# Later wdec load and a new spread of the row sums in the second aggregation pass, and shifted weight splits in the last pass, of a two-layer GNN kernel

A Trainium2 kernel in raw Bass, reviewed for correctness before it was run.

## The reference

~~~python
import numpy as np
import jax
import jax.numpy as jnp
def _softmax(x, axis=-1):
    return jax.nn.softmax(x, axis=axis)
def _gelu(x):
    return jax.nn.gelu(x, approximate=True)
def _silu(x):
    return jax.nn.silu(x)
def _sigmoid(x):
    return jax.nn.sigmoid(x)
def _layernorm(x, axis=-1, eps=1e-05):
    m = jnp.mean(x, axis=axis, keepdims=True)
    v = jnp.var(x, axis=axis, keepdims=True)
    return (x - m) / jnp.sqrt(v + eps)
def _scatter_add(tgt, idx, src, axis=0):
    return tgt.at[idx].add(src)
def _segment_sum(src, seg, n):
    return jax.ops.segment_sum(src, seg, n)
kernel_name = 'mk_gnn_preln_d2_gnn_r8_d3d61d'
def setup_inputs(seed: int=0):
    np.random.seed(seed)
    _w = jnp.asarray
    def _rec_inputs():
        import jax
        import jax.numpy as jnp
        _gk = jax.random.key(seed)
        x = 0.5 + 0.2886 * jax.random.normal(jax.random.fold_in(_gk, 1), (1250, 1024), jnp.float32)
        src = jax.random.randint(jax.random.fold_in(_gk, 2), (20000,), 0, 1250, jnp.int32)
        dst = jax.random.randint(jax.random.fold_in(_gk, 3), (20000,), 0, 1250, jnp.int32)
        _o = jnp.argsort(dst, stable=True)
        src = src[_o]
        dst = dst[_o]
        edge_weight = jax.random.uniform(jax.random.fold_in(_gk, 12), (20000,), jnp.float32, 0.0, 0.999998)
        return (x, src, dst, edge_weight)
    x, src, dst, edge_weight = _rec_inputs()
    def _L0_gnn_setup():
        import jax, jax.numpy as jnp
        import numpy as np
        N_NODES = 6250
        N_EDGES = 100000
        IN_SIZE = 1024
        EMB = 500
        key = jax.random.key(seed)
        ks = jax.random.split(key, 9)
        x = jax.random.uniform(ks[0], (N_NODES, IN_SIZE), dtype=jnp.float32)
        edge_index = jax.random.randint(ks[1], (2, N_EDGES), 0, N_NODES, dtype=jnp.int32)
        edge_weight = jax.random.uniform(ks[2], (N_EDGES,), dtype=jnp.float32)
        s = 0.05
        wenc = jax.random.normal(ks[3], (EMB, IN_SIZE), dtype=jnp.float32) * s
        benc = jax.random.normal(ks[4], (EMB,), dtype=jnp.float32) * s
        wdec = jax.random.normal(ks[5], (IN_SIZE, EMB), dtype=jnp.float32) * s
        bdec = jax.random.normal(ks[6], (IN_SIZE,), dtype=jnp.float32) * s
        conv_weight = jax.random.normal(ks[7], (EMB, EMB), dtype=jnp.float32) * 0.1
        lin_weight = jax.random.normal(ks[8], (EMB, EMB), dtype=jnp.float32) * 0.1 + jnp.eye(EMB, dtype=jnp.float32)
        return {'x': x, 'edge_index': edge_index, 'edge_weight': edge_weight, 'wenc': wenc, 'benc': benc, 'wdec': wdec, 'bdec': bdec, 'conv_weight': conv_weight, 'lin_weight': lin_weight}
    _L0_gnn_all = _L0_gnn_setup()
    _L0_gnn_in = {k: v for k, v in _L0_gnn_all.items() if k in ('wenc', 'benc', 'wdec', 'bdec', 'conv_weight', 'lin_weight')}
    del _L0_gnn_all
    def _L1_gnn_setup():
        import jax, jax.numpy as jnp
        import numpy as np
        N = 2500
        E = 40000
        D_IN = 1024
        D_OUT = 1024
        key = jax.random.key(seed)
        k1, k2, k3, k4 = jax.random.split(key, 4)
        x = jax.random.normal(k1, (N, D_IN), dtype=jnp.float32)
        edge_index = jax.random.randint(k2, (2, E), 0, N, dtype=jnp.int64)
        W = jax.random.normal(k3, (D_OUT, D_IN), dtype=jnp.float32) * (1.0 / np.sqrt(D_IN))
        b = jax.random.normal(k4, (D_OUT,), dtype=jnp.float32) * 0.01
        return {'x': x, 'edge_index': edge_index, 'W': W, 'b': b}
    _L1_gnn_all = _L1_gnn_setup()
    _L1_gnn_in = {k: v for k, v in _L1_gnn_all.items() if k in ('W', 'b')}
    del _L1_gnn_all
    return {'x': x, 'src': src, 'dst': dst, 'edge_weight': edge_weight, 'L0_gnn_wenc': _L0_gnn_in['wenc'], 'L0_gnn_benc': _L0_gnn_in['benc'], 'L0_gnn_wdec': _L0_gnn_in['wdec'], 'L0_gnn_bdec': _L0_gnn_in['bdec'], 'L0_gnn_conv_weight': _L0_gnn_in['conv_weight'], 'L0_gnn_lin_weight': _L0_gnn_in['lin_weight'], 'L1_gnn_W': _L1_gnn_in['W'], 'L1_gnn_b': _L1_gnn_in['b']}
def reference(x, src, dst, edge_weight, L0_gnn_wenc, L0_gnn_benc, L0_gnn_wdec, L0_gnn_bdec, L0_gnn_conv_weight, L0_gnn_lin_weight, L1_gnn_W, L1_gnn_b):
    import jax
    import jax.numpy as jnp
    def _L0_gnn_ref(x, edge_index, edge_weight, wenc, benc, wdec, bdec, conv_weight, lin_weight):
        import jax, jax.numpy as jnp
        import numpy as np
        N_NODES = 6250
        N_EDGES = 100000
        IN_SIZE = 1024
        EMB = 500
        h = jax.nn.sigmoid(x @ wenc.T + benc)
        h2 = h @ conv_weight
        src, dst = (edge_index[0], edge_index[1])
        msgs = h2[src] * edge_weight[:, None]
        agg = jax.ops.segment_sum(msgs, dst, num_segments=x.shape[0])
        hout = agg + h @ lin_weight.T
        p = hout @ wdec.T + bdec
        return p
    def _L1_gnn_ref(x, edge_index, W, b):
        import jax, jax.numpy as jnp
        import numpy as np
        N = 2500
        E = 40000
        D_IN = 1024
        D_OUT = 1024
        num_nodes = x.shape[0]
        self_idx = jnp.arange(num_nodes, dtype=edge_index.dtype)
        ei = jnp.concatenate([edge_index, jnp.stack([self_idx, self_idx], axis=0)], axis=1)
        row, col = (ei[0], ei[1])
        h = jnp.einsum('nd,od->no', x, W) + b
        deg = jnp.zeros((num_nodes,), dtype=h.dtype).at[row].add(1.0)
        deg_inv_sqrt = deg ** (-0.5)
        norm = deg_inv_sqrt[row] * deg_inv_sqrt[col]
        msg = norm[:, None] * h[col]
        out = jax.ops.segment_sum(msg, row, num_segments=num_nodes)
        return out
    edge_index = jnp.stack([src, dst])
    h = jnp.maximum(_layernorm(x, axis=-1), 0.0)
    x = x + _L0_gnn_ref(h, edge_index, edge_weight, L0_gnn_wenc, L0_gnn_benc, L0_gnn_wdec, L0_gnn_bdec, L0_gnn_conv_weight, L0_gnn_lin_weight)
    h = jnp.maximum(_layernorm(x, axis=-1), 0.0)
    x = x + _L1_gnn_ref(h, edge_index, L1_gnn_W, L1_gnn_b)
    return x
_drawn_inputs = setup_inputs
def setup_inputs(seed=0):
    import zlib
    import numpy as np
    out = dict(_drawn_inputs(seed))
    spreads = {}
    factors = {'L0_gnn_benc': 2.943, 'L0_gnn_bdec': 8.0, 'L1_gnn_b': 64.0}
    for name, (base, spread) in spreads.items():
        noise = np.random.default_rng([zlib.crc32(name.encode()), seed]).standard_normal(out[name].shape)
        drawn = base * np.exp(spread * noise) if base else spread * noise
        out[name] = jnp.asarray(drawn.astype(out[name].dtype))
    for name, factor in factors.items():
        out[name] = (out[name] * factor).astype(out[name].dtype)
    return out
~~~

## The kernel before

This version failed with a data race:

~~~text
RaceCondition: Single-core race (core 0)
READ(cnt_87) without proper synchronization with prior op WRITE(wd_raw_178) that updates wd_in to 16, but this READ only waited on wd_in >= 0. The prior op is SDMA packets on HWDGE queue of SP (qSPDynamicHW) engines 0,1,2,3,4,5,6,7,8,9,10,11,12,13,14,15 (#80 on engine 0).
Prior Instruction I-367 :  SP DMACopy wait:S[flipped]>=160 out=[dt.float32@wd_raw_178_set:[[4096, 128], [1024, 4], [1, 1024]]] in=[dt.float32@wdec_set:[[1024, 128], [131072, 4], [1, 1024]]] queue=qSPDynamicHW mode=Copy oob_is_err=True cce_op=AluOpType.bypass single_packet=False ant_dge_precooked=True  update:S[wd_in]+=16
Current Instruction I-2495 : DVE TensorScalarPtr wait:S[loops_in]>=1 out=[dt.float16@weighted_146_set:[[1250, 128], [1, 1250]], dt.float32@csum_75_set:[[10, 128], [1, 1]]] in=[dt.float16@cnt_87_set:[[12800, 128], [1, 1250]], 1, dt.float32@dis_row_54_set:[[1280, 128], [1, 1250]]] op0=AluOpType.mult reverse0=False op1=AluOpType.mult reverse1=False apply_transpose=False is_tensor_scalar_addr=False is_scalar_tensor_tensor=True is_tensor_tensor_scan=False negate_second_output=False  update:S[rows_summed]++1
~~~

Parts that the change does not touch are left out, as marked.

~~~python
from contextlib import ExitStack
import concourse.bass as bass
from concourse import mybir
ALU = mybir.AluOpType
ACT = mybir.ActivationFunctionType
AX = mybir.AxisListType.X
F32 = mybir.dt.float32
F32R = mybir.dt.float32r
F16 = mybir.dt.float16
BF16 = mybir.dt.bfloat16
I32 = mybir.dt.int32
U32 = mybir.dt.uint32
NODES, D, F, EDGES = 1250, 1024, 500, 20000
P = 128
T = 10
KD = D // P
KF = 4
FP = KF * P
B = 2 * P
NB = 5
S = 500
NS = 3
W = 25
NW = NODES // W
WS = S // W
WC = W * T
SUB = 5
SD = W // SUB
KC = SD * T
ROWS = NODES // SD
EP = 125
RG = ROWS // EP
ALIGN = 16
ROW = 128
HC = EDGES // ALIGN // EP
CH = EDGES // EP
RING = 3
UNITS = 4
STG = 4
XBANKS = 6
LATE = 2
XRING = 6
WPARTS = 3
LAG = 2
SIGS = 4
FIRST = 6
AHEAD = 2
OPEN = 4.0
PAIR = 2
HSCALE = 1024.0
MAGIC = 12582912.0
EPS = 1e-5
KEY, SLO, W1, W2, W3 = range(5)
NODESP = P * T
HK = KD // 2
LEFTS = 4
ZCOLS = 2 * P * NB
PRODUCTS = (
# ... lines 59 to 66 left out
NP = len(PRODUCTS)
FINAL = {out: p for p, (_, _, out) in enumerate(PRODUCTS)}
CHAIN = {p: max([q for q in range(p) if PRODUCTS[q][1] == PRODUCTS[p][1]], default=None) for p in range(NP)}
LEFT_SUMS = {2: ((0, 0), (1, 0), (0, 0)), 4: ((0, 1), (0, 1), (0, 0)), 5: ((0, 0), (1, 1), (0, 0))}
RIGHTS = (
# ... lines 72 to 79 left out
NK = len(RIGHTS) - 2
RIGHT_AT = ((1, 2), (1, 13), (13, 14), (24, 24), (None, 25), (None, 34), (None, 36))
TRADES = ((0, 2), (1, None), (2, 3), (None, 4), (3, None), (4, 5), (None, 6))
# ... lines 83 to 90 left out
def schedule():
# ... lines 92 to 99 left out
    def mix(*lists):
        return [s for _, _, s in sorted(((j + 0.5) / len(l), i, s) for i, l in enumerate(lists) for j, s in enumerate(l))]
    cut_we = [("cut", "we", k) for k in range(KD)]
    cut_wc = [("cut", "wc", k) for k in range(KF)]
    cut_wl = [("cut", "wl", k) for k in range(KF)]
    opening = [("swl", 0, f) for f in range(KF)]
    t0 = turn(0)
    lo = [("lo", *s) for s in t0]
    steps = statistics(0)[:3] + [("starts",), ("idents",)] + statistics(0)[3:] + norms(0) + statistics(1)[:3] + cut_we[:1]
    steps += t0[:1] + statistics(1)[3:] + cut_we[1:2] + t0[1:2] + lo[:2] + cut_we[2:3] + t0[2:] + cut_we[3:4] + lo[2:]
    steps += cut_we[4:6] + norms(1)[:1] + cut_we[6:] + norms(1)[1:] + [("parts",)]
    dense = encoder(0)[:PAIR] + [("fields",)] + turn(1) + statistics(2) + norms(2) + encoder(0)[PAIR:] + [("edges",)]
    for b in range(1, NB):
        e = encoder(b)
        dense += e[:1] + (turn(b + 1) if b + 1 < NB else [])
        if b == NB - 2:
            dense += [("load", "wc")]
        if b + 2 < NB:
            dense += mix(e[1:], statistics(b + 2) + norms(b + 2))
        elif b + 1 < NB:
            dense += e[1:]
        else:
            dense += e[1:2] + mix(e[2:], cut_wc)
    dense += [("load", "wl")] + [("g", t) for t in range(4)] + mix(cut_wl, [("g", t) for t in range(4, T)]) + opening[:2]
    def due(w):
        return w + OPEN * (NW - w) / NW
    stream = [(0, ("hot", 0)), (0, ("hot", 1))]
    for w in range(NW):
        stream += [(due(w), ("win", w))]
        if w == WS + STG:
            stream += [(due(w), ("raw", 0))]
        if w + 2 < NW:
            stream += [(due(w), ("hot", w + 2))]
    begin = dense.index(("edges",)) + 1
    total, spent, late = sum(s[0] in ("e", "g", "swl") for s in dense[begin:]), 0, []
    for i, s in enumerate(dense + [("end",)]):
        while stream and i >= begin and (stream[0][0] * total <= spent * NW or s[0] == "end"):
            if stream[0][1] == ("hot", 0):
                steps += [("lo", *g) for g in late]
                late = []
            steps += [stream.pop(0)[1]]
            if len(late) > LAG:
                steps += [("lo", *late.pop(0))]
        if s[0] != "end":
            steps += [s]
            if i >= begin:
                spent += s[0] in ("e", "g", "swl")
        if s[0] in ("e", "g", "t", "edges"):
            late += [s]
        if len(late) > LAG:
            steps += [("lo", *late.pop(0))]
    steps += [("lo", *g) for g in late]
    steps += [("general",)]
    sums = list(range(T))
    for n in range(NS):
        if n:
            steps += [("swl", n, f) for f in range(KF)]
        units = [("unit", n, k) for k in range(T)]
        steps += units[:AHEAD] + (opening[2:] if n == 0 else [])
        for k in range(T):
            steps += units[k + AHEAD:k + AHEAD + 1]
            steps += [("sk", n, k)]
            if n == 0:
                steps += [("degree", k)] + ([("flip", k)] if k < T - 2 else [])
            if (n, k) == (1, 0):
                steps += [("degrees",), ("row",), ("flip", T - 2), ("flip", T - 1), ("load", "wd")]
            if n == 1 and k > 2:
                steps += [("rowsum", sums.pop(0)) for _ in range(2 - k % 2)]
            if n == NS - 1 and k % 2 == 0 and k // 2 < KF:
                steps += [("cut", "wd", k // 2)]
        if n + 1 < NS:
            steps += [("raw", n + 1)]
        steps += [("s", n)]
    for t in range(T):
        steps += [("p", t), ("stats1", t), ("roots1", t), ("norm1", t)]
        if t:
            steps += [("h1lo", t - 1)]
    steps += [("h1lo", T - 1), ("load", "w1")]
    steps += [("layer1",), ("bias",)]
    shares = [("share", t) for t in range(T)]
    products = [(p, b) for p in range(NP) for b in range(NB)]
    for b in range(NB):
        for f in range(KD):
            steps += [("z", b, f)]
            if b < 3 and f % 2:
                steps += shares[:1]
                shares = shares[1:]
            here = KD * b + f
            for i, (_, _, minus) in enumerate(RIGHTS):
                if minus and RIGHT_AT[i][0] == here:
                    steps += [("mix", i, k) for k in range(HK)]
            for i in range(len(RIGHTS)):
                if RIGHT_AT[i][1] == here:
                    steps += [("right", i, k) for k in range(HK)]
        steps += [("fold", b)]
        if b >= NB - LEFTS + 1:
            steps += [("left", *products[b - NB + LEFTS - 1])]
    steps += [("trade",)]
    for i, (p, b) in enumerate(products):
        steps += [("sum", *s) for s in products[i + LEFTS:i + LEFTS + 1] if s[0] in LEFT_SUMS]
        steps += [("left", *s) for s in products[i + LEFTS - 1:i + LEFTS]]
        steps += [("o", p, b)]
        if b == NB - 1 and p + 2 < NP:
            steps += [("fetch", p + 2)]
    return steps
def build(nc, x, edge_rows, heads_dst, nat_src, nat_dst, nat_w,
          wenc, benc, wdec, wconv, wlin, w1, b1, out):
    adj = nc.dram_tensor("adj_scratch", (P, NW, WC), F32).ap()
    rest = nc.dram_tensor("rest_scratch", (P, T, NODES), F16).ap()
    row = nc.dram_tensor("row_scratch", (T, P), F32).ap()
    kept = nc.dram_tensor("right_scratch", (NK, P, 2, HK, D // 2), F32).ap()
    STEPS = schedule()
    banks_of, before_in_bank, accs, frees, his, last, turns = {}, {}, {}, {}, {}, {}, {}
    def bank_for(g, first, n):
        i = turns.get((first, n), 0)
        turns[first, n] = i + 1
        banks_of[g] = first + i % n
        before_in_bank[g] = last.get(banks_of[g])
        last[banks_of[g]] = g
    dense = (0, XBANKS)
    for s in STEPS:
        if s[0] == "p":
            dense = (0, 8)
        if s[0] == "swl":
            bank_for(("s", s[1], s[2]), *dense)
        elif s[0] in ("t", "e", "g", "z", "edges"):
            bank_for(s, *dense)
        elif s[0] == "o":
            if CHAIN[s[1]] is None:
                bank_for(s, *dense)
            else:
                banks_of[s] = banks_of["o", CHAIN[s[1]], s[2]]
                last[banks_of[s]] = s
        elif s[0] == "p":
            for i in range(2):
                bank_for((*s, i), *dense)
        if s[0] in ("t", "e", "g", "z", "s", "p", "o", "edges"):
            parts = {"s": KF, "p": 2}.get(s[0])
            for g in [s] if parts is None else [(*s, i) for i in range(parts)]:
                accs[g] = len(accs)
                if s[0] != "z":
# ... lines 241 to 243 left out
    nth = {(p, b): p * NB + b for p in range(NP) for b in range(NB)}
    sums = {s: i + 1 for i, s in enumerate([s for s in STEPS if s[0] in ("fold", "sum")])}
    mixes = {s[1:]: i + 1 for i, s in enumerate([s for s in STEPS if s[0] == "mix"])}
    made = {p: i for i, (p, _, _) in enumerate(RIGHTS)}
    cuts = {s: i for i, s in enumerate([s for s in STEPS if s[0] == "cut"])}
    with ExitStack() as ctx:
        base = (nc.sbuf_base + 31) // 32 * 32
        def at(name, shape, dt, off):
            n = 1
            for s in shape[1:]:
                n *= s
            assert base + off + n * (2 if dt in (F16, BF16) else 4) <= nc.sbuf_usable_end, name
            return nc.alloc_sbuf_tensor_at(name, shape, dt, offset=base + off)
        def sem(name):
            return ctx.enter_context(nc.semaphore(name))
        top = [0]
        def small(name, shape, dt):
# ... lines 261 to 263 left out
            off = top[0]
            top[0] += (n * (2 if dt in (F16, BF16) else 4) + 31) // 32 * 32
            return at(name, shape, dt, off)
        kkey = small("kkey", [128, ROWS, 2], BF16)
# ... lines 268 to 303 left out
        R_HT = (top[0] + 31) // 32 * 32
        R_C = R_HT + 40000
        R_H0T = R_HT + 4 * KD * ZCOLS + 4 * 8192 + 1024
        R_STG = R_H0T + 32768
        R_RAW = R_STG + 4000 + SIGS * B * 4
        R_G = R_RAW + 20000
        R_OX = R_G + 40960
        R_X = R_OX + (RING * SUB * (256 + 8 * KC) + 31) // 32 * 32
        R_END = R_X + 4 * 4096
        assert R_C + 32768 <= R_H0T and base + R_END <= nc.sbuf_usable_end, (base + R_END, nc.sbuf_usable_end)
        hT = [at(f"hT{i}", [P, KF, NODES], F32R, R_HT + 20000 * i) for i in range(2)]
        cnt = at("cnt", [P, T, NODESP], F16, R_C)
# ... lines 316 to 320 left out
        we = [at(f"we{i}", [P, KD, F], F32R, R_G + 16000 * i) for i in range(2)]
        h0 = [at(f"h0_{i}", [P, D], F32, R_X + 4096 * i if i < 4 else R_G + 32768 + 4096 * (i - 4)) for i in range(XRING)]
        edges = at("edges", [EP, RG, 3, ROW], I32, R_RAW)
        er = [at(f"er{i}", [EP, RG, ROW], F32, R_RAW + 3072 + 1024 * i) for i in range(5)]
# ... lines 325 to 342 left out
        st = hT
        wd = [at("wd_hi", [P, KF, D], F32R, R_C + 16384), at("wd_lo", [P, KF, D], F32R, R_C)]
        x1_at = [4096 * i for i in range(4)] + [R_RAW - R_H0T + 3616 + 4096 * i for i in range(4)] + [R_RAW - R_H0T - 480, 16384]
        x1 = [at(f"x1_{t}", [P, D], F32, R_H0T + o) for t, o in enumerate(x1_at)]
# ... lines 347 to 358 left out
        left = [at(f"left{j}", [P, LEFTS, HK, P], F32R, left_at + 2048 * LEFTS * j) for j in range(2)]
        assert right_at + 32768 <= R_H0T and left_at + 4096 * LEFTS <= R_RAW - 480
        cut_of = {
            "we": (at("we_raw", [P, KD, F], F32, R_G + 16000), we),
            "wc": (at("wc_raw", [P, KF, F], F32, R_X + 8000), wc),
            "wl": (at("wl_raw", [P, KF, F], F32, R_H0T + 8000), wl),
            "wd": (at("wd_raw", [P, KF, D], F32, R_C), wd),
        }
        bank = [ctx.enter_context(nc.psum_tensor(f"bank{i}", [128, 512], F32)) for i in range(8)]
# ... lines 368 to 373 left out
        x_in = [sem(f"x_in{t}") for t in range(T)]
        cut_in = {n: sem(f"{n}_in") for n in ("wc", "wl", "wd")}
        we_in = [sem(f"we_in{i}") for i in range(2)]
        w1_in = [sem(f"w1_in{i}") for i in range(len(RIGHTS))]
# ... lines 378 to 386 left out
        right_ready = sem("right_ready")
        raw_in = [sem(f"raw_in{n}") for n in range(NS)]
        raw_again = sem("raw_again")
        xb_in = [sem(f"xb_in{t}") for t in range(T)]
# ... lines 391 to 415 left out
        cut_hi = sem("cut_hi")
        cut_ready = {n: sem(f"{n}_ready") for n in ("we", "wc", "wl", "wd")}
        sig_ready = sem("sig_ready")
        mv_ready = sem("mv_ready")
# ... lines 420 to 423 left out
        deg_parts = sem("deg_parts")
        deg_sums = sem("deg_sums")
        dsq_ready = sem("dsq_ready")
        rstd_ready = sem("rstd_ready")
# ... lines 428 to 438 left out
        row_in = sem("row_in")
        rows_summed = sem("rows_summed")
        rest_sums = sem("rest_sums")
        rest_summed = sem("rest_summed")
# ... lines 443 to 458 left out
        def read_done(eng, g):
            if g[0] == "z":
                eng.wait_ge(zs_ready, KD * g[1] + g[2] + 1)
            else:
                eng.wait_ge(bank_free, frees[g] + 1)
        def cut_done(eng, name, k):
# ... lines 465 to 470 left out
        def loaded(eng, name, k):
            eng.wait_ge(we_in[k * 2 // KD] if name == "we" else cut_in[name], 16)
        def side(b, place):
            t, h = place
# ... lines 475 to 482 left out
        def _(sp):
# ... lines 484 to 496 left out
            for s in STEPS:
# ... lines 498 to 501 left out
                elif s[0] == "general":
# ... lines 503 to 506 left out
                    with sp.If(m != 0):
                        for i, a in enumerate((nat_src, nat_dst)):
                            sp.dma_start(gen_i[i][:], a).then_inc(gen_in, 16)
                        sp.dma_start(gen[0][:], nat_w).then_inc(gen_in, 16)
                        sp.wait_ge(gen_out, 16 * 2 * NW)
                        sp.wait_ge(gen_deg, NW + 1)
                        sp.wait_ge(raw_in[0], 16)
                        load_raw(0, raw_again)
                    sp.wait_ge(stage_ready, NW)
                elif s[0] == "t" and s[2] == KD // 2 - 1:
                    acc_done(sp, s)
                    for t in range(2 * s[1] + XRING, min(2 * s[1] + XRING + 2, T)):
                        sp.dma_start(h0[t % XRING][0:tile_rows(t), :], rows(x, t)).then_inc(x_in[t], 16)
                elif s == ("load", "wc"):
                    acc_done(sp, ("t", NB - 1, KD // 2 - 1))
                    sp.dma_start(cut_of["wc"][0][:], wconv.rearrange("(k p) f -> p k f", p=P)).then_inc(cut_in["wc"], 16)
                elif s == ("load", "wl"):
                    acc_done(sp, ("e", NB - 1, KF - 1))
                    sp.dma_start(cut_of["wl"][0][:], wlin.rearrange("(k p) f -> p k f", p=P)).then_inc(cut_in["wl"], 16)
                elif s[:2] == ("load", "w1"):
                    def fourth(h):
                        return w1[512 * h[0]:512 * (h[0] + 1), 512 * h[1]:512 * (h[1] + 1)].rearrange("(k p) f -> p k f", p=P)
                    def bring(i):
                        _, first, minus = RIGHTS[i]
                        sp.dma_start(whole[slot_of(i)][:], fourth(first)).then_inc(w1_in[i], 16)
                        if minus and minus != "before":
                            sp.dma_start(second[slot_of(i)][:], fourth(minus)).then_inc(w1_in[i], 16)
                    acc_done(sp, ("p", T - 1, 1))
                    for i in range(2):
                        bring(i)
                elif s[0] == "trade":
                    for i, j in TRADES:
                        if i is not None:
                            sp.wait_ge(right_ready, HK * (i + 1))
                            sp.dma_start(kept[i], both[slot_of(i)][:].bitcast(F32)).then_inc(kept_out[i], 16)
                        if j is not None:
                            sp.wait_ge(kept_out[j - 2], 16)
                            bring(j)
                elif s[0] == "fetch":
                    p = s[1]
                    acc_done(sp, ("o", p - 2, NB - 1))
                    sp.dma_start(both[p % 2][:].bitcast(F32), kept[made[p]]).then_inc(kept_in[p], 16)
                elif s[0] == "raw":
                    n = s[1]
                    if n:
                        sp.wait_ge(unit_ready, T * n)
                    else:
                        for i in range(STG):
                            sp.wait_ge(stage_out[i], 16 * len(range(i, WS, STG)))
                    load_raw(n, raw_in[n])
                elif s[0] == "row":
                    sp.wait_ge(dis_ready, 1)
                    with nc.allow_non_contiguous_dma("single words"):
                        sp.dma_start(row.rearrange("t p -> p t"), dis[:]).then_inc(row_out, 16)
                    sp.wait_ge(row_out, 16)
                    sp.dma_start(dis_row[:], row.rearrange("t p -> (t p)").unsqueeze(0).broadcast_to([P, NODESP])).then_inc(row_in, 16)
                elif s[0] == "flip":
                    k = s[1]
                    if k == 0:
                        sp.wait_ge(stage_ready, NW)
                        acc_done(sp, ("g", T - 1))
                        sp.wait_ge(blank, 1)
                    sp.wait_ge(loops_in, k + 1)
                    sp.dma_start(a2[:, :, P * k:P * (k + 1)], cnt[:, k, :], transpose=True).then_inc(flipped, 16)
                elif s == ("load", "wd"):
                    sp.wait_ge(deg_sums, 1)
                    sp.wait_ge(flipped, 16 * T)
                    sp.dma_start(cut_of["wd"][0][:], wdec.rearrange("(k p) f -> p k f", p=P)).then_inc(cut_in["wd"], 16)
                elif s == ("s", NS - 1):
                    sp.wait_ge(wl_used, NS)
                    for t in range(T):
                        if t == 4:
                            sp.wait_ge(unit_ready, T * NS)
                        if t == T - 1:
                            acc_done(sp, ("s", NS - 1, KF - 1))
                        sp.dma_start(x1[t][0:tile_rows(t), :], rows(x, t)).then_inc(xb_in[t], 16)
                    sp.wait_ge(rows_summed, T)
                    sp.dma_start(b1_bc[:], b1.broadcast_to([P, D])).then_inc(b1_in, 16)
                elif s[0] == "layer1":
                    read_done(sp, ("p", T - 1, 1))
                    sp.wait_ge(rows_summed, T)
                    m = sp.value_load(missed[0:1, 0:1], min_val=0, max_val=1)
                    with sp.If(m != 0):
                        for b in range(NB):
                            if b:
                                sp.wait_ge(rest_used, b)
                            sp.dma_start(a2_rest[:, :, 0:block_cols(b)], rest[:, :, B * b:B * b + block_cols(b)]).then_inc(rest_in, 16)
                            sp.wait_ge(rest_in, 16 * (b + 1))
                    sp.wait_ge(stage_ready, NW)
                elif s[0] == "o":
                    p, b = s[1:]
                    t, i = PRODUCTS[p][2]
                    if FINAL[t, i] == p:
                        half = slice(512 * i, 512 * (i + 1))
                        read_done(sp, s)
                        sp.dma_start(rows(out, 2 * b + t)[:, half], x1[2 * b + t][0:tile_rows(2 * b + t), half]).then_inc(out_done, 16)
            sp.wait_ge(out_done, 16 * 2 * T)
        @block.gpsimd
        def _(pool):
            def iota(o, pattern, first, step):
                nc.gpsimd.iota(o, pattern, base=first, channel_multiplier=step,
                               allow_small_or_imprecise_dtypes=True).then_inc(iotas, 1)
            iota(lane[:], [[1, 128]], 0, 0)
            iota(pcol[:], [[0, 1]], 0, 1)
            iota(firsts[:], [[SD, ROWS]], 0, 0)
            nc.gpsimd.memset(mv[:], 1.0).then_inc(iotas, 1)
            iota(wbase[:], [[-SD * EP, RG]], 0, -SD)
            iota(iota_s[:], [[1, 128]], 0, 0)
            iota(iota_k[:], [[1, WC]], 1, 0)
            nc.gpsimd.memset(epsc[:], EPS).then_inc(iotas, 1)
            nc.gpsimd.memset(ones[:], 1.0).then_inc(iotas, 1)
            nc.gpsimd.memset(ones16[:], 1.0).then_inc(iotas, 1)
            nc.gpsimd.memset(minus_half[:], -0.5).then_inc(iotas, 1)
            pool.wait_ge(iotas, 11)
            nc.gpsimd.memset(hT[0][96:128, KF - 1, :].bitcast(F32), 1.0).then_inc(bias_rows, 1)
            nc.gpsimd.memset(hT[1][96:128, KF - 1, :].bitcast(F32), 0.0).then_inc(bias_rows, 1)
            pool.wait_ge(bias_rows, 2)
            for s in STEPS:
                if s[0] == "starts":
                    pool.wait_ge(starts_ready, 1)
                    for j in range(RG):
                        nc.gpsimd.indirect_dma_start(edges[:, j, :, :].rearrange("p f e -> p (f e)"), None, edge_rows,
                                                     bass.IndirectOffsetOnAxis(ap=start[:, j:j + 1], axis=0)).then_inc(rows_in, 16)
                    nc.gpsimd.memset(cnt[:, :, NODES:NODESP], 0.0).then_inc(blank, 1)
                elif s[0] == "var":
                    t0, t1 = s[1:]
                    pool.wait_ge(var_ready, t0 // 2 + 1)
                    nc.gpsimd.tensor_tensor(std[:, t0:t1], dis[:, t0:t1], minus_half[:, 0:t1 - t0], ALU.pow).then_inc(power_ready, 1)
                elif s[0] == "general":
                    pool.wait_ge(missed_ready, 1)
                    m = pool.value_load(missed[0:1, 0:1], min_val=0, max_val=1)
# ... lines 638 to 645 left out
                    pool.wait_ge(stage_ready, NW)
                elif s == ("load", "w1"):
                    acc_done(pool, ("p", T - 1, 1))
                    nc.gpsimd.memset(zs[:, :, NODES:ZCOLS], 0.0).then_inc(pad_ready, 1)
                elif s[0] == "z" and s[2] == 0:
                    b = s[1]
                    m = pool.value_load(missed[0:1, 0:1], min_val=0, max_val=1)
                    with pool.If(m != 0):
                        acc_done(pool, ("z", b - 1, KD - 1) if b else ("p", T - 1, 1))
                        pool.wait_ge(rest_sums, 1)
                        nc.gpsimd.dma_start(a2_rest[:, :, 0:block_cols(b)], rest[:, :, B * b:B * b + block_cols(b)]).then_inc(rest_again, 16)
# ... lines 657 to 665 left out
        def _(act):
            act.wait_ge(iotas, 11)
            nc.scalar.activation(csum[:, 0:1], epsc[:], ACT.Sigmoid)
            for s in STEPS:
# ... lines 670 to 675 left out
                elif s[0] == "roots1":
# ... lines 677 to 679 left out
                    nc.scalar.activation(std[0:n, t:t + 1], mv[0:n, t:t + 1, 1], ACT.Sqrt, bias=epsc[0:n, :]).then_inc(std_ready, 1)
                elif s[0] == "degrees":
                    act.wait_ge(deg_sums, 1)
                    nc.scalar.activation(dsq[:], deg[:], ACT.Sqrt).then_inc(dsq_ready, 1)
                elif s[0] == "cut":
                    raw_w, parts = cut_of[s[1]]
                    loaded(act, s[1], s[2])
# ... lines 687 to 790 left out
                elif s[0] == "left":
                    p, b = s[1:]
                    left_free(act, p, b)
                    if p == 3:
                        act.wait_ge(summed, sums["fold", b])
                    elif p in LEFT_SUMS:
                        act.wait_ge(summed, sums["sum", p, b])
                    else:
                        act.wait_ge(zs_ready, KD * (b + 1))
                    if b == NB - 1:
                        act.wait_ge(pad_ready, 1)
                    nc.scalar.copy(left[0][:, nth[p, b] % LEFTS, :, :], side(b, PRODUCTS[p][0])).then_inc(left_hi, 1)
                elif s[0] == "right":
                    i, k = s[1:]
                    if (i, k) in mixes:
                        act.wait_ge(mixed, mixes[i, k])
                    else:
                        act.wait_ge(w1_in[i], 16)
                    nc.scalar.copy(right[slot_of(i)][0][:, k, :], whole[slot_of(i)][:, k, :]).then_inc(right_hi, 1)
# ... lines 810 to 818 left out
        def _(dve):
# ... lines 820 to 828 left out
            def statistics(t, src, n, rows):
                for i in range(2):
                    if n > 1 and i == 0:
                        dve.wait_ge(mv_ready, n - 1)
                    ins = v.bn_stats(stats[0:rows, t % 2, i, :], src[:, 512 * i:512 * (i + 1)])
# ... lines 834 to 851 left out
            for s in STEPS:
# ... lines 853 to 870 left out
                elif s[0] == "scale":
# ... lines 872 to 877 left out
                    v.scalar_tensor_tensor(nbias[:, t0:t1], mv[:, t0:t1, 0], -1.0, rstd[:, t0:t1], ALU.mult, ALU.mult).then_inc(rstd_ready, 1)
                elif s[0] == "cut":
                    cut_lo(dve, v, s)
                elif s[0] == "fields":
# ... lines 882 to 1032 left out
                elif s[0] == "degree":
# ... lines 1034 to 1038 left out
                    v.tensor_tensor(cnt[:, k, P * k:P * k + n], cnt[:, k, P * k:P * k + n], ident16[:, 0:n], ALU.add).then_inc(loops_in, 1)
                elif s[0] == "degrees":
                    m = dve.value_load(missed[0:1, 0:1], min_val=0, max_val=1)
                    with dve.If(m != 0):
# ... lines 1043 to 1045 left out
                    dve.wait_ge(deg_parts, T)
                    v.tensor_scalar(deg[:], deg[:], 1.0, None, ALU.add).then_inc(deg_sums, 1)
                    dve.wait_ge(dsq_ready, 1)
                    link(v.reciprocal(dis[:], dsq[:]))
# ... lines 1050 to 1069 left out
                elif s[0] == "h1lo":
# ... lines 1071 to 1074 left out
                    v.tensor_tensor(h1[1][0:n, t, :], relu1[0:n, t % 2, :], h1[0][0:n, t, :], ALU.subtract).then_inc(h1_ready, 1)
                elif s[0] == "rowsum":
                    k = s[1]
                    dve.wait_ge(row_in, 16)
                    dve.wait_ge(loops_in, k + 1)
                    v.scalar_tensor_tensor(weighted[:], cnt[:, k, 0:NODES], 1.0, dis_row[:, 0:NODES], ALU.mult, ALU.mult,
                                           accum_out=csum[:, k:k + 1]).then_inc(rows_summed, 1)
                elif s[0] == "bias":
                    dve.wait_ge(rows_summed, T)
                    m = dve.value_load(missed[0:1, 0:1], min_val=0, max_val=1)
                    with dve.If(m != 0):
# ... lines 1086 to 1098 left out
                elif s[0] == "sum":
                    p, b = s[1:]
                    place, one, other = LEFT_SUMS[p]
                    dve.wait_ge(summed, sums[s] - 1)
                    v.tensor_tensor(side(b, place), side(b, one), side(b, other), ALU.subtract).then_inc(summed, 1)
                elif s[0] == "mix":
                    i, k = s[1:]
                    if RIGHTS[i][2] == "before":
# ... lines 1107 to 1109 left out
                        minus = whole[slot_of(i - 1)]
                    else:
                        dve.wait_ge(w1_in[i], 32)
                        minus = second[slot_of(i)]
# ... lines 1114 to 1122 left out
                elif s[0] == "right":
                    i, k = s[1:]
                    dve.wait_ge(right_hi, HK * i + k + 1)
                    if i + 1 < len(RIGHTS) and RIGHTS[i + 1][2] == "before":
                        dve.wait_ge(mixed, mixes[i + 1, k])
                    v.tensor_tensor(right[slot_of(i)][1][:, k, :], whole[slot_of(i)][:, k, :],
# ... lines 1129 to 1141 left out
        def _(pe):
# ... lines 1143 to 1152 left out
            def layer1_z(o, b, f, tiles, parts):
                c = block_cols(b)
                for k in tiles:
# ... lines 1156 to 1158 left out
                    for part in parts:
                        if part:
                            pe.wait_ge(rest_again, 16 * (b + 1))
                        moving = a2_rest[0:n, k, 0:c] if part else a2[0:n, k, B * b:B * b + c]
                        for i in range(2):
                            ins = pe.matmul(o, h1[i][0:n, k, 128 * f:128 * (f + 1)], moving,
                                            start=(k == 0 and part == 0 and i == 0),
                                            stop=(k == T - 1 and part == parts[-1] and i == 1),
                                            skip_group_check=True)
                return ins
            def layer1(parts):
                for s in STEPS[STEPS.index(("layer1",)) + 1:]:
                    if s[0] == "bias":
                        if len(parts) > 1:
# ... lines 1173 to 1175 left out
                            for b in range(NB):
                                pe.wait_ge(rest_in, 16 * (b + 1))
                                for k in range(T):
                                    n = tile_rows(k)
                                    for t in range(2 * b, 2 * b + 2):
                                        ins = pe.matmul(o[0:tile_rows(t), 2 * t:2 * t + 2],
                                                        a2_rest[0:n, k, P * (t - 2 * b):P * (t - 2 * b) + tile_rows(t)],
                                                        dis16[0:n, k, :], start=(b == 0 and k == 0 and t == 0), stop=(k == T - 1),
                                                        skip_group_check=True)
                                ins.then_inc(rest_used if b < NB - 1 else rest_sums, 1)
                            pe.wait_ge(cb_ready, 1)
                    elif s[0] == "z":
                        b, f = s[1:]
                        c = block_cols(b)
                        if b == 0 and f < FIRST:
                            if f == 0:
                                banks = []
# ... lines 1193 to 1195 left out
                            ins = layer1_z(banks[f][:, 0:c], 0, f, range(T - LATE, T), parts)
                        else:
                            ins = layer1_z(take(s)[:, 0:c], b, f, range(T), parts)
                        ins.then_inc(acc_ready, 1)
                    elif s[0] == "o":
                        p, b = s[1:]
                        slot = nth[p, b] % LEFTS
                        if CHAIN[p] is None:
                            o = take(s)
                        else:
                            o = bank[banks_of[s]]
                            read_done(pe, ("o", CHAIN[p], b))
                        pe.wait_ge(left_ready, nth[p, b] + 1)
                        if p < 2:
                            pe.wait_ge(right_ready, HK * (made[p] + 1))
                        else:
                            pe.wait_ge(kept_in[p], 16)
                        for k in range(HK):
                            ins = product(o[:], [left[j][:, slot, k, :] for j in range(2)], [right[p % 2][j][:, k, :] for j in range(2)],
                                          CHAIN[p] is None and k == 0, k == HK - 1)
                        ins.then_inc(acc_ready, 1)
            pe.wait_ge(iotas, 11)
            pe.wait_ge(before_ready, 1)
            for j in range(RG):
                for c in range(HC):
                    ins = pe.matmul(wbank[1][0:EP, 2 * ROWS + 2 + j:2 * ROWS + 3 + j], before[:, c, EP * j:EP * (j + 1)], ones16[0:EP, :],
                                    start=(j == 0 and c == 0), stop=(c == HC - 1), skip_group_check=True)
            ins.then_inc(starts_acc, 1)
            for s in STEPS:
                if s[0] == "edges":
                    pe.wait_ge(fields_ready, 1)
                    for i, (o, c) in enumerate(((wbank[0], 0), (wbank[0], ROWS), (wbank[1], 0), (wbank[1], ROWS), (take(s), 0))):
                        for j in range(RG):
                            ins = pe.matmul(o[:, c + EP * j:c + EP * (j + 1)], fld[:, i, j, :], identb[0:EP, 0:EP],
                                            start=(c == 0 and j == 0), stop=True, skip_group_check=True)
                        if i == 3:
                            ins.then_inc(fields_turned, 1)
# ... lines 1233 to 1249 left out
                elif s[0] == "t":
                    b, q = s[1:]
                    o = take(s)
                    ahead = [(g, 0) for g in range(KD // 2)] if s == ("t", 0, 0) else []
                    rest_of = [(q, 1)] if b == 0 else [(q, 0), (q, 1)]
                    for g, j in ahead + rest_of:
                        t = 2 * b + j
# ... lines 1257 to 1264 left out
                elif s[0] == "e":
                    b, f = s[1:]
                    if b == 0 and f < PAIR:
                        group = range(PAIR) if f == 0 else ()
                    else:
                        group = (f,)
                    os = [take(("e", b, g))[0:feat_rows(g), 0:block_cols(b)] for g in group]
                    for k in range(KD if group else 0):
                        read_done(pe, ("t", b, k // 2))
                        cut_done(pe, "we", k)
# ... lines 1275 to 1343 left out
                elif s[0] == "p":
                    t = s[1]
                    n = tile_rows(t)
                    for i in range(2):
# ... lines 1348 to 1350 left out
                        for k in range(KF):
                            cut_done(pe, "wd", k)
                            r = feat_rows(k) + (k == KF - 1)
                            ins = product(o, [st[j][0:r, k, P * t:P * t + n] for j in range(2)],
                                          [wd[j][0:r, k, 512 * i:512 * (i + 1)] for j in range(2)], k == 0, k == KF - 1)
                        ins.then_inc(acc_ready, 1)
                elif s[0] == "layer1":
# ... lines 1358 to 1363 left out
def kernel(**inputs):
# ... lines 1365 to 1387 left out
    args = [nc.dram_tensor(n, v.shape, mybir.dt.from_np(v.dtype), kind="ExternalInput").ap() for n, v in arrays.items()]
    out = nc.dram_tensor("out", (NODES, D), F32, kind="ExternalOutput").ap()
# ... lines 1390 to 1393 left out
~~~

## The change

The decoder weights `wd_raw` are loaded over the memory of the edge-count matrix `cnt`, so the load now waits until all ten row sums have read `cnt`. The `("load", "wd")` step moves from the start of pass n=1 to its end and waits on `rows_summed` instead of `deg_sums`. The ten row sums are redistributed so that they finish by k=8 of that pass. The four `wd` splits move to k=3, 5, 7 and 9 of the last pass, which gives the later load time to land.

~~~diff
--- before.py
+++ after.py
@@ -161,13 +161,15 @@
             steps += [("sk", n, k)]
             if n == 0:
                 steps += [("degree", k)] + ([("flip", k)] if k < T - 2 else [])
             if (n, k) == (1, 0):
-                steps += [("degrees",), ("row",), ("flip", T - 2), ("flip", T - 1), ("load", "wd")]
+                steps += [("degrees",), ("row",), ("flip", T - 2), ("flip", T - 1)]
             if n == 1 and k > 2:
-                steps += [("rowsum", sums.pop(0)) for _ in range(2 - k % 2)]
-            if n == NS - 1 and k % 2 == 0 and k // 2 < KF:
-                steps += [("cut", "wd", k // 2)]
+                steps += [("rowsum", sums.pop(0)) for _ in range(1 if k in (4, 6) else 2) if sums]
+            if (n, k) == (1, T - 1):
+                steps += [("load", "wd")]
+            if n == NS - 1 and k % 2 and k > 1:
+                steps += [("cut", "wd", k // 2 - 1)]
         if n + 1 < NS:
             steps += [("raw", n + 1)]
         steps += [("s", n)]
     for t in range(T):
@@ -568,9 +570,9 @@
                         sp.wait_ge(blank, 1)
                     sp.wait_ge(loops_in, k + 1)
                     sp.dma_start(a2[:, :, P * k:P * (k + 1)], cnt[:, k, :], transpose=True).then_inc(flipped, 16)
                 elif s == ("load", "wd"):
-                    sp.wait_ge(deg_sums, 1)
+                    sp.wait_ge(rows_summed, T)
                     sp.wait_ge(flipped, 16 * T)
                     sp.dma_start(cut_of["wd"][0][:], wdec.rearrange("(k p) f -> p k f", p=P)).then_inc(cut_in["wd"], 16)
                 elif s == ("s", NS - 1):
                     sp.wait_ge(wl_used, NS)
~~~

## The check

The check is the build for the chip, then a run in the instruction-level simulator with its race detector on. The run must end, and the outputs must be finite and agree with the reference within bounds. The ways it can end:

A. it passes
B. a data race: two accesses to the same memory (SBUF, PSUM or DRAM) that nothing orders, a PSUM bank conflict among them
C. a semaphore race: a wait that different increments can meet, or an increment or clear that is not ordered with a wait and can change what the wait sees
D. deadlock or hang: instructions wait on each other for ever, whether the build finds the cycle, the simulator stops, or the run times out
E. NaN or inf turns up in an output or on the way
F. wrong values: finite, but they differ from the reference by more than the check allows
G. a read of memory that was never written or still holds another tile's data, or an access out of bounds
H. the build refuses the kernel: no space, an operand or instruction that the hardware rules do not allow, or a check of the builder such as low-precision accumulation
I. the chip stops the program with an error

## The review, before the run

**wd_raw over cnt (the reported race).** `cnt` takes 10·1280·2 = 25600 bytes from `R_C`. `wd_raw` and `wd_lo` take `R_C`..+16384, and `wd_hi` takes +16384..+32768.

The readers of `cnt` are the degree work, the ten transposing `flip` DMAs and the ten `rowsum` instructions. SP now runs `sp.wait_ge(rows_summed, T)` and `sp.wait_ge(flipped, 16 * T)` before the DMA. That covers the row sums and flips directly.

Dropping `deg_sums` is safe. A rowsum needs `row_in`, which needs SP's `dis_ready` wait. DVE reaches `dis` only after `dve.wait_ge(deg_parts, T)` and the `deg_sums` add. DVE's rowsums also follow "degrees" in its program order.

`wd_hi` also overlaps the last 9216 bytes of `cnt`. ACT writes it only after `loaded(...)` sees `wd_in` at 16, so it inherits the same order.

**Counts.** Rowsums at k=3..9 are 2, 1, 2, 1, 2, 2, 0, which is 10 in all. The `if sums` filter stops `pop` on an empty list at k=9. `rows_summed` reaches exactly T=10, and each of 0..9 appears once. Cuts: `k % 2 and k > 1` gives k=3, 5, 7, 9, so `k // 2 - 1` is 0, 1, 2, 3. That is all KF=4 pieces in rising order. The `cuts` numbering is built from STEPS, so it follows the move.

**Deadlock.** SP's new wait sits at (1, 9), before `("raw", 2)`. The last rowsum is at (1, 8). What DVE needs before it from SP was issued earlier on SP:
- `row` at (1, 0).
- `raw` 1 at the end of n=0.

Only units of n=2 need `raw` 2. `wd` cuts start at (2, 3), after the load in every queue's order, and the `p` matmuls come after the last cut. No cycle.

**Semaphores.** `wd_in` has one DMA and one threshold, 16. `rows_summed` has one producer, DVE, with in-order increments. `flipped` reaches 160 from ten DMAs and is waited on in full.

**Later reuse.** SP has now waited for all rowsums before the x1 and `b1_bc` loads. ACT, DVE and PE are ordered behind them through `wd_in` or `cut_done`. Later users of the scratch `weighted` and of the count area are therefore better ordered than before.

**Rowsum operands.** `cnt[:, k, 0:NODES]` follows `loops_in >= k+1`. `dis_row` follows `row_in`. Flattening `row` (t p) gives node order 128t+p, matching the columns of `cnt`. `csum` is fp32; the fp16 output is scratch. The instruction already built in the previous version, so a new build refusal is unlikely.

**Least trusted place.** The earlier run stopped at rowsum 0 (`loops_in>=1`), so nothing after it has been exercised in this arrangement. All ten rowsums write the same `weighted[:]` with no wait on `rows_summed` between them. Two of them now run back to back at k=3.

They are writes from one in-order DVE queue and nothing shown reads `weighted`, so order of landing is the queue's own. The DVE page warns of stale same-engine read-after-write, and that does not apply here. A detector that demanded a semaphore for same-engine write-after-write would object.

The visible "sum" step waits only on `summed` before overwriting a side of `zs` that earlier splits read. If DVE computes those low parts, that is a write after earlier reads on one engine.

The address of `weighted` is in an omitted line, so an overlap with a buffer live in pass n=1 cannot be excluded. The ACT warm-up write to `csum[:, 0:1]` is far earlier, and DVE has since waited on many ACT results.

**Numerics.** The change alters order only. Counts, scales and splits are the same, and no new uninitialised read appears.

Chances: A 0.68, B 0.19, C 0.01, D 0.03, E 0.01, F 0.04, G 0.02, H 0.01, I 0.01.

Forecast: A

## The result

The version failed with a data race.

~~~text
RaceCondition: Single-core race (core 0)
WRITE(weighted_146) without proper synchronization with prior op WRITE(weighted_146) which is DVE instruction #347, but this WRITE is only synchronized with DVE instructions through #343.
Prior Instruction I-2495 : DVE TensorScalarPtr wait:S[loops_in]>=1 out=[dt.float16@weighted_146_set:[[1250, 128], [1, 1250]], dt.float32@csum_75_set:[[10, 128], [1, 1]]] in=[dt.float16@cnt_87_set:[[12800, 128], [1, 1250]], 1, dt.float32@dis_row_54_set:[[1280, 128], [1, 1250]]] op0=AluOpType.mult reverse0=False op1=AluOpType.mult reverse1=False apply_transpose=False is_tensor_scalar_addr=False is_scalar_tensor_tensor=True is_tensor_tensor_scan=False negate_second_output=False  update:S[rows_summed]++1
Current Instruction I-2498 : DVE TensorScalarPtr wait:S[loops_in]>=2 out=[dt.float16@weighted_146_set:[[1250, 128], [1, 1250]], dt.float32@csum_75_set+1:[[10, 128], [1, 1]]] in=[dt.float16@cnt_87_set+1280:[[12800, 128], [1, 1250]], 1, dt.float32@dis_row_54_set:[[1280, 128], [1, 1250]]] op0=AluOpType.mult reverse0=False op1=AluOpType.mult reverse1=False apply_transpose=False is_tensor_scalar_addr=False is_scalar_tensor_tensor=True is_tensor_tensor_scan=False negate_second_output=False  update:S[rows_summed]++1
~~~

## The repair

A later version passed the same check. Against the failing version:

~~~diff
--- before.py
+++ after.py
@@ -159,24 +159,22 @@
         for k in range(T):
             steps += units[k + AHEAD:k + AHEAD + 1]
             steps += [("sk", n, k)]
             if n == 0:
                 steps += [("degree", k)] + ([("flip", k)] if k < T - 2 else [])
             if (n, k) == (1, 0):
                 steps += [("degrees",), ("row",), ("flip", T - 2), ("flip", T - 1)]
             if n == 1 and k > 2:
                 steps += [("rowsum", sums.pop(0)) for _ in range(1 if k in (4, 6) else 2) if sums]
-            if (n, k) == (1, T - 1):
-                steps += [("load", "wd")]
             if n == NS - 1 and k % 2 and k > 1:
                 steps += [("cut", "wd", k // 2 - 1)]
         if n + 1 < NS:
-            steps += [("raw", n + 1)]
+            steps += [("raw", n + 1)] + ([("load", "wd")] if n == 1 else [])
         steps += [("s", n)]
     for t in range(T):
         steps += [("p", t), ("stats1", t), ("roots1", t), ("norm1", t)]
         if t:
             steps += [("h1lo", t - 1)]
     steps += [("h1lo", T - 1), ("load", "w1")]
     steps += [("layer1",), ("bias",)]
     shares = [("share", t) for t in range(T)]
     products = [(p, b) for p in range(NP) for b in range(NB)]
@@ -1073,18 +1071,20 @@
                     t = s[1]
                     n = tile_rows(t)
                     dve.wait_ge(relu_ready, T + t + 1)
                     dve.wait_ge(h1_hi_ready, t + 1)
                     v.tensor_tensor(h1[1][0:n, t, :], relu1[0:n, t % 2, :], h1[0][0:n, t, :], ALU.subtract).then_inc(h1_ready, 1)
                 elif s[0] == "rowsum":
                     k = s[1]
                     dve.wait_ge(row_in, 16)
                     dve.wait_ge(loops_in, k + 1)
+                    if k:
+                        dve.wait_ge(rows_summed, k)
                     v.scalar_tensor_tensor(weighted[:], cnt[:, k, 0:NODES], 1.0, dis_row[:, 0:NODES], ALU.mult, ALU.mult,
                                            accum_out=csum[:, k:k + 1]).then_inc(rows_summed, 1)
                 elif s[0] == "bias":
                     dve.wait_ge(rows_summed, T)
                     m = dve.value_load(missed[0:1, 0:1], min_val=0, max_val=1)
                     with dve.If(m != 0):
                         dve.wait_ge(rest_sums, 1)
                         pc = bank[0][:, 0:2 * T].rearrange("p (t i) -> p t i", i=2)
                         v.tensor_reduce(dsq[:], pc, AX, ALU.add).then_inc(rest_summed, 1)
~~~

## Which parts matter

Each of these was run through the same check:

- only the part of the repair at lines 168 to 169 (from `if (n, k) == (1, T - 1):`) of the failing version: failed with a data race, as before
- only the part of the repair at lines 173 to 173 (from `steps += [("raw", n + 1)]`) of the failing version: failed with a data race, as before
- only the part of the repair at lines 1082 to 1082 (from `v.scalar_tensor_tensor(weighted[:], cnt[:, k, 0:NODES], 1.0, dis_row[:`) of the failing version: passed the check

## Why

Every `rowsum` step writes its product to the same scratch tensor. `v.scalar_tensor_tensor(weighted[:], cnt[:, k, 0:NODES], ...)` sends the useful result to `csum[:, k:k + 1]`, one column per step, but the fp16 elementwise output always covers all of `weighted`.

Before it the step waits only with `dve.wait_ge(row_in, 16)` and `dve.wait_ge(loops_in, k + 1)`. `row_in` is raised by a DMA issued from SP. `loops_in` is raised by the `degree` steps of pass n=0, long before. Neither wait says that the previous row sum has finished. The increment that does say so, `.then_inc(rows_summed, 1)`, was waited on by SP and by the later `bias` step, but not by the next row sum.

At (n, k) = (1, 3) the new spread gives `range(2)`, so `("rowsum", 0)` and `("rowsum", 1)` stand next to each other in `STEPS`. The message matches these two. The prior instruction waits `S[loops_in]>=1` and accumulates into `csum_75` at offset 0. The current one waits `S[loops_in]>=2`, reads `cnt_87` at +1280 and accumulates into `csum_75` at +1. Both write `weighted_146` in full.

The prior one is DVE instruction #347. The waits in front of the second write prove completion only through #343, so the write-after-write on `weighted` has no order that the detector accepts. Issue from one DVE queue did not count as such an order.

The missing wait was not brought in by the change. The earlier version had the same `rowsum` body, and its spread `2 - k % 2` put row sums 1 and 2 side by side at k=4. That run stopped at row sum 0 on the `wd_raw` conflict, so nothing behind it was tested. Whether it would have raced at that pair is not run.

The repair adds `if k:` and `dve.wait_ge(rows_summed, k)` before the instruction. `sums.pop(0)` takes the row sums in the order 0 to 9 and each adds one. A value of k therefore means that row sums 0 to k-1 have completed. The wait cannot block for ever on the queue's account, because those instructions precede it in the same DVE program.

This creates a real completion order between the two writes, so it does not merely hide them from the check.

The runs of parts decide the rest. The added wait alone passed. Removing `("load", "wd")` from (1, T - 1) alone failed with a data race, and so did adding it after `("raw", n + 1)` alone. Together those two parts place the `wd` load behind the `raw` load in SP's order, and neither puts an order between the two row sums.

The passing run with only the wait also shows that the changed load (`sp.wait_ge(rows_summed, T)` with `sp.wait_ge(flipped, 16 * T)`) and the moved `cut` steps meet the check as they stand.

The evidence does not settle which wait supplied the order through #343, nor whether row sums one trip apart would have been ordered by other waits. A separate scratch per row sum might also remove the conflict; that is not run.

## On a chip

Probably only the checker objects: both writes come from the in-order DVE queue, each row sum has its own `csum` column, and no line shown reads `weighted`. The Trainium skill, "VectorE: DVE Perf Modes", measures stale same-engine read-after-write without a semaphore, but gives no measurement of write-after-write, so harmlessness rests on the code shown and lines left out could read `weighted`.

## The review in hindsight

The review found the exact place. It wrote that "All ten rowsums write the same `weighted[:]` with no wait on `rows_summed` between them" and that "Two of them now run back to back at k=3". It also said a detector demanding a semaphore for same-engine write-after-write would object, then chose A.

The step that went wrong is resting the forecast on "so order of landing is the queue's own". It took it as more likely, without support in the code shown, that the detector accepts queue order within one engine.

The visible code pointed the other way. DVE waits on its own `rows_summed` in the `bias` step. A `sum` step on DVE does `dve.wait_ge(summed, sums[s] - 1)` before it raises `summed` itself. Pool waits `pool.wait_ge(iotas, 11)` and `pool.wait_ge(bias_rows, 2)` on its own increments. These shown steps treat same-engine order as something to be waited for, and the `rowsum` step has no such wait. The review did note that the `sum` step waits on `summed`, but it looked there at a write after earlier reads and did not take that wait as a sign that same-engine order needs one.

Its account of the `wd` load, the counts and the absence of a cycle held: the run with only the added wait passed with all of those unchanged.

## What to carry to other kernels

When steps on DVE share a scratch output, check that a wait or an explicit drain puts each after the completion of the one before, even if nothing reads the scratch; in this check, issue order on the DVE queue did not count. When a change puts such steps side by side, look for the wait that covers the last instruction of the same engine. A run that stops at its first race says nothing about the code behind it, so that code needs the same search after the reported race is repaired.
